# A change to a kernel

A Trainium2 kernel in raw Bass for eight cores. Each change is traced through the code before it is run; then its result is given, and at the end why.

## The inputs

From the reference program:

~~~python
kernel_name = 'mk_seq_postln_d1_jaxref_2048_fbcebd'
def setup_inputs(seed: int = 0):
    np.random.seed(seed)
    _w = jnp.asarray
    def _L0_attn_setup():
        import jax, jax.numpy as jnp
        import numpy as np
        D_MODEL = 2048
        N_HEADS = 16
        HEAD_DIM = D_MODEL // N_HEADS
        NEG_BIG = -1e+30
        key = jax.random.key(seed)
        ks = jax.random.split(key, 9)
        B, T = (2, 2048)
        s_in = 1.0 / np.sqrt(D_MODEL)
        s_hd = 1.0 / np.sqrt(D_MODEL)
        return {'q_input': jax.random.normal(ks[0], (B, T, D_MODEL), dtype=jnp.float32), 'Wq': jax.random.normal(ks[1], (D_MODEL, D_MODEL), dtype=jnp.float32) * s_in, 'bq': jnp.zeros((D_MODEL,), dtype=jnp.float32), 'Wk': jax.random.normal(ks[2], (HEAD_DIM, D_MODEL), dtype=jnp.float32) * s_in, 'bk': jnp.zeros((HEAD_DIM,), dtype=jnp.float32), 'Wv': jax.random.normal(ks[3], (HEAD_DIM, D_MODEL), dtype=jnp.float32) * s_in, 'bv': jnp.zeros((HEAD_DIM,), dtype=jnp.float32), 'Wo': jax.random.normal(ks[4], (D_MODEL, D_MODEL), dtype=jnp.float32) * s_hd, 'bo': jnp.zeros((D_MODEL,), dtype=jnp.float32)}
    _L0_attn_in = _L0_attn_setup()
    def _L0_ffn_setup():
        import jax, jax.numpy as jnp
        import numpy as np
        B, S, D, H = (4, 2048, 2048, 8192)
        def fwht(x):
            orig_shape = x.shape
            n = orig_shape[-1]
            x = x.reshape(-1, n)
            h = 1
            while h < n:
                xb = x.reshape(-1, n // (2 * h), 2, h)
                a = xb[:, :, 0, :]
                b = xb[:, :, 1, :]
                x = jnp.stack([a + b, a - b], axis=2).reshape(-1, n)
                h *= 2
            scale = jnp.asarray(1.0 / np.sqrt(n), dtype=x.dtype)
            return (x * scale).reshape(orig_shape)
        key = jax.random.key(seed)
        kx, k1, k2, k3 = jax.random.split(key, 4)
        x = jax.random.normal(kx, (B, S, D), dtype=jnp.float32)
        W1 = jax.random.normal(k1, (H, D), dtype=jnp.float32) * (1.0 / np.sqrt(D))
        W2 = jax.random.normal(k2, (D, H), dtype=jnp.float32) * (1.0 / np.sqrt(H))
        W3 = jax.random.normal(k3, (H, D), dtype=jnp.float32) * (1.0 / np.sqrt(D))
        return {'x': x, 'W1': W1, 'W2': W2, 'W3': W3}
    _L0_ffn_in = _L0_ffn_setup()
    _d = {
        "L0_attn_q_input": _L0_attn_in["q_input"],
        "L0_attn_Wq": _L0_attn_in["Wq"],
        "L0_attn_bq": _L0_attn_in["bq"],
        "L0_attn_Wk": _L0_attn_in["Wk"],
        "L0_attn_bk": _L0_attn_in["bk"],
        "L0_attn_Wv": _L0_attn_in["Wv"],
        "L0_attn_bv": _L0_attn_in["bv"],
        "L0_attn_Wo": _L0_attn_in["Wo"],
        "L0_attn_bo": _L0_attn_in["bo"],
        "L0_ffn_W1": _L0_ffn_in["W1"],
        "L0_ffn_W2": _L0_ffn_in["W2"],
        "L0_ffn_W3": _L0_ffn_in["W3"],
    }
    _x0 = _d["L0_attn_q_input"]
    _d["L0_attn_q_input"] = jax.random.normal(jax.random.fold_in(jax.random.key(seed), 1), (2, 4096, 2048), dtype=_x0.dtype)
    del _x0
    return _d
~~~

## The kernel

This version passes the check below. Parts that the changes do not touch are left out, as marked.

~~~python
import contextlib
import numpy as np
import ml_dtypes
import concourse.bass as bass
import concourse.mybir as mybir
from concourse.alu_op_type import AluOpType as ALU
from concourse.bass_utils import run_bass_kernel_spmd
F32 = mybir.dt.float32
BF16 = mybir.dt.bfloat16
U8 = mybir.dt.uint8
I32 = mybir.dt.int32
AF = mybir.ActivationFunctionType
AX = mybir.AxisListType
B, T, D, HN, HD, HF = 2, 4096, 2048, 16, 128, 8192
DC = D // 128
J = 8
NG = 4
SC = float(1.0 / np.sqrt(128.0))
FW = float(1.0 / np.sqrt(8192.0))
EPS_LN = 1.0e-5
SUM_LOW = float(np.float32(1e-20).view(np.int32))
SUM_HIGH = float(np.float32(1e20).view(np.int32))
def build_program():
    nc = bass.Bass("TRN2", target_bir_lowering=False)
    XBT = nc.dram_tensor("XBT", [D, T], BF16, kind="ExternalInput")
    XW = nc.dram_tensor("XW", [128, DC * 1536], BF16, kind="ExternalInput")
    XOWN = nc.dram_tensor("XOWN", [1024, D], F32, kind="ExternalInput")
    WQH = nc.dram_tensor("WQH", [12, 128, DC * 128], BF16, kind="ExternalInput")
    WKS = nc.dram_tensor("WKS", [128, DC * 128], BF16, kind="ExternalInput")
    WVS = nc.dram_tensor("WVS", [128, DC * 128], BF16, kind="ExternalInput")
    WOS = nc.dram_tensor("WOS", [4, 128, 16 * 512], BF16, kind="ExternalInput")
    W1S = nc.dram_tensor("W1S", [64, 128, DC * 128], BF16, kind="ExternalInput")
    W3S = nc.dram_tensor("W3S", [64, 128, DC * 128], BF16, kind="ExternalInput")
    W2S = nc.dram_tensor("W2S", [4, 32, 128, 1024], BF16, kind="ExternalInput")
    BQC = nc.dram_tensor("BQC", [128, 16], F32, kind="ExternalInput")
    BKC = nc.dram_tensor("BKC", [128, 1], F32, kind="ExternalInput")
    BVR = nc.dram_tensor("BVR", [128, 128], F32, kind="ExternalInput")
    BOR = nc.dram_tensor("BOR", [128, D], F32, kind="ExternalInput")
    CONSTI = nc.dram_tensor("CONSTI", [128, 256], BF16, kind="ExternalInput")
    MASKI = nc.dram_tensor("MASKI", [128, 128], BF16, kind="ExternalInput")
    EPSI = nc.dram_tensor("EPSI", [128, 2], F32, kind="ExternalInput")
    OUT = nc.dram_tensor("OUT", [J, 128, D], F32, kind="ExternalOutput")
    X1D = nc.dram_tensor("X1D", [J, 128, D], F32)
    stack = contextlib.ExitStack()
    with stack:
        ent = stack.enter_context
        def sem(name):
            return ent(nc.semaphore(name))
        GA = ent(nc.sbuf_tensor("GA", [128, 209920], U8))
        CB = ent(nc.sbuf_tensor("CB", [128, 256], BF16))
        BQ = ent(nc.sbuf_tensor("BQ", [128, 16], F32))
        BK = ent(nc.sbuf_tensor("BK", [128, 1], F32))
        BVB = ent(nc.sbuf_tensor("BVB", [128, 128], F32))
        RS = ent(nc.sbuf_tensor("RS", [128, 136], F32))
        BAD = ent(nc.sbuf_tensor("BAD", [128, 4], F32))
        BADB = ent(nc.sbuf_tensor("BADB", [128, 2], BF16))
        FLAG = ent(nc.sbuf_tensor("FLAG", [128, 1], I32))
        LNS = ent(nc.sbuf_tensor("LNS", [128, 256], F32))
        EPSB = ent(nc.sbuf_tensor("EPSB", [128, 2], F32))
        PS = ent(nc.psum_tensor("PS", [128, 4096], F32))
        pb = [PS[:, i * 512:i * 512 + 512] for i in range(8)]
        dCB = sem("dCB")
        dMask = sem("dMask")
        dBQ = sem("dBQ")
        dEPS = sem("dEPS")
        dBK = sem("dBK")
        dBV = sem("dBV")
        dBO = sem("dBO")
        dWK = sem("dWK")
        dWV = sem("dWV")
        dXW = [sem("dXW%d" % i) for i in range(16)]
        dWQH = [sem("dWQH%d" % i) for i in range(6)]
        dXTB = [sem("dXTB%d" % i) for i in range(3)]
        dR = [sem("dR%d" % i) for i in range(8)]
        dWO = [sem("dWO%d" % i) for i in range(4)]
        dAT = [sem("dAT%d" % i) for i in range(2)]
        dX1T = sem("dX1T")
        dW1 = [sem("dW1%d" % i) for i in range(3)]
        dW3 = [sem("dW3%d" % i) for i in range(3)]
        dX1W = sem("dX1W")
        dX1R = sem("dX1R")
        dW2 = [sem("dW2%d" % i) for i in range(16)]
        dOUTL = sem("dOUTL")
        dOUTR = sem("dOUTR")
        tK = sem("tK")
        tV = sem("tV")
        tQ = sem("tQ")
        tQK = sem("tQK")
        tAV = sem("tAV")
        tAT = sem("tAT")
        tO = sem("tO")
        tG = sem("tG")
        tL = sem("tL")
        tH = sem("tH")
        tW2 = sem("tW2")
        tDend = sem("tDend")
        vQ = sem("vQ")
        vV = sem("vV")
        vWarm = sem("vWarm")
        vInit = sem("vInit")
        vSum = sem("vSum")
        vRec = sem("vRec")
        vAN = sem("vAN")
        vAT = sem("vAT")
        vO = sem("vO")
        vBN = sem("vBN")
        vAggr = sem("vAggr")
        vNM = sem("vNM")
        vHM = sem("vHM")
        vX1 = sem("vX1")
        vBf = sem("vBf")
        vLast = sem("vLast")
        vD = sem("vD")
        vBN2 = sem("vBN2")
        vAggr2 = sem("vAggr2")
        vNeg2 = sem("vNeg2")
        vNM2 = sem("vNM2")
        sK = sem("sK")
        sQ = sem("sQ")
        sE = sem("sE")
        sLn = sem("sLn")
        sRs = sem("sRs")
        sSil = sem("sSil")
        sHid = sem("sHid")
        sLn2 = sem("sLn2")
        sRs2 = sem("sRs2")
        sNB2 = sem("sNB2")
        sNM2 = sem("sNM2")
        pMask = sem("pMask")
        pBO = sem("pBO")
        vBad = sem("vBad")
        tBad = sem("tBad")
        vFlag = sem("vFlag")
        tM = sem("tM")
        vM = sem("vM")
        vSplit = sem("vSplit")
        tSh = sem("tSh")
        vSh = sem("vSh")
        vSet = sem("vSet")
        zStopped = sem("zStopped")
        zCleared = sem("zCleared")
        block = ent(nc.Block())
        GB = GA.bitcast(BF16)
        GF = GA.bitcast(F32)
        def vb(off, n):
            return GB[:, off // 2: off // 2 + n]
        def vf(off, n):
            return GF[:, off // 4: off // 4 + n]
        O_R = 0
        O_WO = 65536
        O_B = 131072
        O_C = 163840
        O_KT = 163840
        O_VP = 172032
        O_MASK = 180736
        O_PB = 181248
        O_AN = 191488
        O_SAFE = 193536
        O_BO = 197632
        O_XTM = 205824
        O_XTB = 0
        O_WK = 49152
        O_WQ = 57344
        O_XW = 81920
        R = vf(O_R, J * D)
        kT = vb(O_KT, 4096)
        VW = 136
        vP = vb(O_VP, 32 * VW)
        vP3 = vP.rearrange("p (s x) -> p s x", x=VW)
        maskP = vb(O_MASK, 128)
        NP = 10
        pbuf = [vb(O_PB + i * 1024, 512) for i in range(NP)]
        attn = [vb(O_AN + i * 1024, 512) for i in range(2)]
        bo = vf(O_BO, 2048)
        x1tm = vb(O_XTM, 2048)
        q5 = vb(O_B, DC * 1024).rearrange("p (k g x h) -> p k g x h", k=J, g=NG, h=4)
        q4r = vb(O_B, DC * 1024).rearrange("p (k g x) -> p k g x", k=J, g=NG)
        x1T4 = vb(O_B, DC * 1024).rearrange("p (k c x) -> p k c x", k=J, c=DC)
        woB = [vb(O_WO + i * 16384, 8192) for i in range(4)]
        wkB = vb(O_WK, 2048)
        wvB = vb(O_WK + 4096, 2048)
        xtb = [vb(O_XTB + i * 16384, 8192) for i in (1, 2, 0)]
        wqh = [vb(O_WQ + i * 4096, 2048) for i in range(6)]
        xw3 = vb(O_XW, DC * 1536).rearrange("p (c x) -> p c x", c=DC)
        w1b = [vb(O_C + i * 4096, 2048) for i in range(3)]
        w3b = [vb(O_C + 12288 + i * 4096, 2048) for i in range(3)]
        O_SIL = O_C + 24576
        silu = [vf(O_SIL + i * 2048, 512) for i in range(2)]
        hbuf = [vb(O_SIL + 4096 + i * 1024, 512) for i in range(2)]
        bfX = vf(O_SIL + 6144, 1024)
        bfY = vf(O_SIL + 10240, 1024)
        O_SPARE = O_SIL + 14336
        O_W2 = O_SIL + 16384
        NW2 = 16
        w2b = [vb(o, 1024) for o in
               [O_W2, O_W2 + 2048]
               + [O_C + sl * 4096 + o for sl in (1, 2, 0) for o in (0, 2048, 12288, 14336)]
               + [O_SIL, O_SIL + 2048]]
        O_HID = [(O_WO, O_R), (O_WO + 32768, O_R + 32768)]
        def hid_off(t, th):
            return O_HID[th][t // 32] + t % 32 * 1024
        def sum_off(i, th):
            return O_HID[th][0] + i * 2048
        def diff_off(i, th):
            if i > 0:
                return O_HID[th][1] + (i - 1) * 2048
            return O_SPARE if th == 0 else O_HID[0][1] + 15 * 2048
        def out_tile(m_at, th):
            i, r = m_at // 4, m_at % 4
            return (sum_off(i, th) if r < 2 else diff_off(i, th)) + r % 2 * 1024
        O_X1 = [O_B + k * 8192 for k in range(4)] + [O_WO + k * 8192 for k in range(4)]
        x1 = [vf(o, 2048) for o in O_X1]
        maskA = vb(O_SAFE, 128)
        negm = vb(O_SAFE + 256, 512)
        ones32 = vb(O_SAFE + 1280, 128)
        split = vb(O_SAFE + 1536, 128).rearrange("p (j i) -> p j i", j=4)
        maxima = vf(O_SAFE + 1792, 32).rearrange("p (j b) -> p j b", j=4)
        rest = vf(O_SAFE + 1920, 4)
        IDN = CB[:, 0:128]
        H128 = CB[:, 128:256]
        NU = J * NG
        def n_exp(k, g):
            return NG * 4 * (k * (k + 1) // 2) + g * 4 * (k + 1)
        tiles = [(k, g, it) for k in range(J) for g in range(NG) for it in range(4 * (k + 1))]
        NT = len(tiles)
        def score_bank(n):
            return (0, 1, 7)[n % 3]
        def p_tile(n):
            return pbuf[n % NP]
        def quarter_of(k, it):
            return max(0, it - 4 * k)
        def n_diag(k, g, it):
            return 4 * (k * NG + g) + it - 4 * k + 1
        def av_bank(u):
            return 2 + 2 * (u % 2)
        NL = 12
# ... lines 237 to 240 left out
        def use_of(n):
            t, th = units[n]
            return t if t < 64 - NL or th == 0 else t + NL
        def last_unit(use):
            return max(n for n in range(128) if use_of(n) == use)
        def g_bank(n):
            return (2, 4, 0, 6)[n % 4]
        LAG = 3
        UT = 2 * NG
        def turn_after(u):
            return n_exp(*divmod(u + 1, NG)) + (3, 4, 5, 5, 5, 5, 5, 5)[u]
        def kv_at(blk, v, i, safe):
            if safe:
                return -1
            t = 1 + 10 * (blk - 6) + 5 * v
            return t + (4 * i // 64 if v else 4 * i // 16)
        def o_from(k):
            return 26 + 78 * k
        def o_at(k, i):
            if k < J - 2:
                return o_from(k) + 70 * i // 64 + 2 * (i // 16)
            return o_from(k) + 74 * i // 32 + 2 * (i // 16) if i < 32 else NT
        def o_bank(k, oc):
            if k < J - 2:
                return 6
            return (6, 6, 6, 0)[oc] if k == J - 2 else (1, 7, 6, 0)[oc]
        def rstd_at(k):
            return o_from(k) + 78
        def norm_at(k):
            n = o_from(k) + 80
            while tiles[n][2] < 2 or tiles[n][2] >= 4 * tiles[n][0] - 3:
                n += 1
            return n
        def load_at(nn):
            k, g, it = tiles[nn]
            if k == 2 and it == 4:
                return 2 + g
            return 6 + g if k == 3 and g < 2 and it == 9 else None
        def bo_at(nn):
            k, g, it = tiles[nn]
            if k in (1, 2) and it == 1:
                return 4 * (k - 1) + g
            if k in (3, 4) and it in (1, 3, 5, 7) and 4 * (k - 3) + g < 6:
                return 8 + 4 * (4 * (k - 3) + g) + it // 2
            return None
        def q_bank(h):
            return 2 * h if h < 4 else 2 * (h % 2)
        def k_bank(blk):
            return 6 if blk >= 6 else 4 + 2 * (blk % 2)
        def v_bank(blk):
            return 6 if blk >= 6 else 5 + 2 * (blk % 2)
        def row_stats(k):
            return LNS[:, k * 32:k * 32 + 32]
        def d_bank(ps_, tt):
            return (0, 1, 6, 7)[tt] if ps_ % 2 else 2 + tt
        ACOLS = 640
        def pieces(k):
            return [(640, 2048)] if k < 7 else [(640, 1344), (1344, 2048)]
        def heads(t):
            return t.rearrange("p (h x) -> p h x", h=4)
        def tensor_program(e, safe):
            def mm(out, lhsT, rhs, start, stop, tp=None):
                if tp is None:
                    return e.matmul(out, lhsT, rhs, start=start, stop=stop,
                                    skip_group_check=True)
                return e.matmul(out, lhsT, rhs, start=start, stop=stop,
                                skip_group_check=True, tile_position=tp)
            def q_mm(h, c, w):
                for th in range(2):
                    m = mm(pb[q_bank(h) + th][:], w, xw3[:, c, th * 512:th * 512 + 512],
                           c == 0, c == DC - 1)
                if c == DC - 1:
                    m.then_inc(tQ, 1)
            def q_head(h):
                e.wait_ge(dWQH[(h - 4) % 6], 16 * ((h - 4) // 6 + 1))
                e.wait_ge(sQ, h - 3 if h < 6 else h - 1)
                e.wait_ge(vQ, h - 3 if h < 6 else h - 1)
                for c in range(DC):
                    q_mm(h, c, wqh[(h - 4) % 6][:, c * 128:c * 128 + 128])
            def k_mm(blk, c):
                m = mm(pb[k_bank(blk)][:], wkB[:, c * 128:c * 128 + 128],
                       xtb[blk % 3][:, c * 512:c * 512 + 512], c == 0, c == DC - 1)
                if c == DC - 1:
                    m.then_inc(tK, 1)
            def v_mm(blk, i):
                kt, c = i // 16, i % 16
                m = mm(pb[v_bank(blk)][:, kt * 128:kt * 128 + 128],
                       xtb[blk % 3][:, c * 512 + kt * 128:c * 512 + kt * 128 + 128],
                       wvB[:, c * 128:c * 128 + 128], c == 0, c == DC - 1)
                if i == 63:
                    m.then_inc(tV, 1)
# ... lines 332 to 367 left out
            def turn(u):
                e.wait_ge(vAN, u + 1)
                for j in range(4):
                    m = mm(pb[av_bank(u)][:, j * 128:j * 128 + 128],
                           attn[u % 2][:, j * 128:j * 128 + 128], IDN, True, True)
                m.then_inc(tAT, 1)
# ... lines 374 to 433 left out
            def maxima_of(k, g):
# ... lines 435 to 453 left out
                e.wait_ge(vSh, u + 1)
            e.wait_ge(dCB, 16)
            e.wait_ge(vInit, 1)
            e.wait_ge(sQ, 16)
# ... lines 458 to 494 left out
            def chain(n, w, bank):
                th = units[n][1]
                for c in range(DC):
                    m = mm(pb[bank][:], w[:, c * 128:c * 128 + 128],
                           x1T4[:, 4 * th:4 * th + 4, c, :], c == 0, c == DC - 1)
                return m
            def h128(n):
                e.wait_ge(vHM, n + 1)
                mm(pb[g_bank(n)][:], H128, hbuf[n % 2], True, True).then_inc(tH, 1)
# ... lines 504 to 520 left out
            def down(ps_, i, tt):
                if (ps_, tt) == (7, 3):
                    down_part(ps_, i, tt, 0, 256, pb[7][:, 0:256])
                    down_part(ps_, i, tt, 256, 512, pb[2][:, 0:256])
                else:
                    down_part(ps_, i, tt, 0, 512, pb[d_bank(ps_, tt)][:])
# ... lines 527 to 567 left out
        def vector_program(e, safe):
            e.memset(vf(O_PB, 256), 0.0).then_inc(vWarm, 1)
            e.memset(vP3[:, :, 128:129], 1.0).then_inc(vInit, 1)
            def q_out(h):
                e.wait_ge(tQ, h + 1)
                e.tensor_scalar_add(q5[:, 4:8, h // 4, :, h % 4], heads(pb[q_bank(h) + 1]),
                                    BQ[:, h:h + 1]).then_inc(vQ, 1)
            def v_out(blk):
                e.wait_ge(tV, blk + 1)
                e.tensor_add(vP3[:, 4 * blk:4 * blk + 4, 0:128], heads(pb[v_bank(blk)]),
                             BVB[:].unsqueeze(1).to_broadcast([128, 4, 128])).then_inc(vV, 1)
# ... lines 579 to 605 left out
            def turned(u):
                k, g = u // NG, u % NG
                e.wait_ge(tAT, u + 1)
                e.tensor_copy(q4r[:, k, g, :], pb[av_bank(u)][:]).then_inc(vAT, 1)
            def o_out(k, oc):
                r = R[:, k * 2048 + oc * 512:k * 2048 + oc * 512 + 512]
                st = row_stats(k)
                e.wait_ge(pBO, 4 * k + oc + 1)
                e.wait_ge(tO, 4 * k + oc + 1)
                e.tensor_add(r, pb[o_bank(k, oc)][:], r).then_inc(vO, 1)
                e.wait_ge(vO, 4 * k + oc + 1)
                e.bn_stats(st[:, oc * 6:oc * 6 + 6], r).then_inc(vBN, 1)
                if oc == 3:
                    e.wait_ge(vBN, 4 * k + 4)
                    e.bn_aggr(st[:, 24:26], st[:, 0:24]).then_inc(vAggr, 1)
            def norm(k):
                st = row_stats(k)
                e.wait_ge(sRs, k + 1)
                e.wait_ge(dX1T, 16 * k)
                e.tensor_scalar(x1tm, R[:, k * 2048:k * 2048 + 2048], st[:, 24:25], st[:, 27:28],
                                op0=ALU.subtract, op1=ALU.mult).then_inc(vNM, 1)
            def beside(nn):
                for blk in (6, 7):
                    if kv_at(blk, 1, 63, safe) == nn:
                        v_out(blk)
                for k in range(J - 1):
                    for oc in range(4):
                        if o_at(k, 16 * oc + 15) == nn:
                            o_out(k, oc)
                    if k < J - 2 and norm_at(k) == nn:
                        norm(k)
# ... lines 637 to 690 left out
            if not safe:
# ... lines 692 to 698 left out
                e.wait_ge(vBad, 3)
                e.tensor_scalar(BAD[:, 2:3], BAD[:, 0:1], SUM_HIGH, None, op0=ALU.is_gt).then_inc(vBad, 1)
                e.tensor_scalar(BAD[:, 3:4], BAD[:, 1:2], SUM_LOW, None, op0=ALU.is_lt).then_inc(vBad, 1)
                e.wait_ge(vBad, 5)
                e.tensor_add(BADB[:, 0:1], BAD[:, 2:3], BAD[:, 3:4]).then_inc(vBad, 1)
            def residual(k):
                st = row_stats(k)
                r = R[:, k * 2048:k * 2048 + 2048]
                e.wait_ge(vNM, k + 1)
                e.tensor_scalar(r, r, st[:, 24:25], st[:, 27:28],
                                op0=ALU.subtract, op1=ALU.mult).then_inc(vX1, 1)
            done = 0
            def eight(i, th, q):
# ... lines 712 to 714 left out
                X = bfX.rearrange("p (t x) -> p t x", t=8)
                Xp = bfX.rearrange("p (a b x) -> p a b x", a=2, b=2)
                Yp = bfY.rearrange("p (a b x) -> p a b x", a=2, b=2)
                Y = bfY.rearrange("p (t x) -> p t x", t=8)
# ... lines 719 to 731 left out
            def four(h, j, th):
                nonlocal done
                v = vb(O_HID[th][h], 16384).rearrange("p (a j x) -> p a j x", a=4, j=8)[:, :, j, :]
                X = bfX.rearrange("p (a x) -> p a x", a=4)
# ... lines 736 to 744 left out
            def two(i, th):
                nonlocal done
                a = vb(sum_off(i, th), 1024)
                b = vb(O_HID[th][1] + i * 2048, 1024)
                e.wait_ge(vBf, done)
                if 16 * th + i > 0:
                    e.wait_ge(vLast, 16 * th + i)
                e.tensor_sub(vb(diff_off(i, th), 1024), a, b).then_inc(vBf, 1)
                e.tensor_add(a, a, b).then_inc(vLast, 1)
                done += 1
# ... lines 755 to 783 left out
            def add_stats(ps_, tt, c0, c1, ps, nth, into):
                k, dq = 4 * (ps_ // 4) + tt, ps_ % 4
                r = x1[k][:, dq * 512 + c0:dq * 512 + c1]
                e.tensor_add(r, ps, r).then_inc(vD, 1)
                e.wait_ge(vD, nth)
                e.bn_stats(into, r).then_inc(vBN2, 1)
            def stats2(k, i):
                return row_stats(k if k < 7 else 0)[:, 6 * i:6 * i + 6]
# ... lines 792 to 806 left out
            def normalise(k):
                st = row_stats(k)
                all_stats = st[:, 0:24] if k < 7 else row_stats(0)[:, 0:30]
                e.wait_ge(vBN2, 16 * (k // 4) + 12 + k % 4 + 1 + (k == 7))
                e.bn_aggr(st[:, 24:26], all_stats).then_inc(vAggr2, 1)
                e.wait_ge(vAggr2, k + 1)
                e.tensor_scalar_mul(st[:, 28:29], st[:, 24:25], -1.0).then_inc(vNeg2, 1)
                e.wait_ge(sRs2, k + 1)
                for c0, c1 in pieces(k):
                    x = x1[k][:, c0:c1]
                    e.tensor_scalar(x, x, st[:, 24:25], st[:, 27:28],
                                    op0=ALU.subtract, op1=ALU.mult).then_inc(vNM2, 1)
# ... lines 819 to 850 left out
            def q_out(h):
                e.wait_ge(tQ, h + 1)
                e.activation(q5[:, 0:4, h // 4, :, h % 4], heads(pb[q_bank(h)]), AF.Identity,
                             bias=BQ[:, h:h + 1]).then_inc(sQ, 1)
            def k_out(blk):
                e.wait_ge(tK, blk + 1)
                e.activation(kT[:, blk * 512:blk * 512 + 512], pb[k_bank(blk)][:], AF.Identity,
                             bias=BK[:]).then_inc(sK, 1)
# ... lines 859 to 874 left out
            def rstd(k):
                st = row_stats(k)
                e.wait_ge(vAggr, k + 1)
                e.activation(st[:, 26:27], st[:, 25:26], AF.Ln, bias=EPSB[:, 1:2]).then_inc(sLn, 1)
                e.wait_ge(sLn, k + 1)
                e.activation(st[:, 27:28], st[:, 26:27], AF.Exp, scale=-0.5).then_inc(sRs, 1)
            e.wait_ge(dEPS, 16)
            if safe:
                k_out(6)
                k_out(7)
            for k in range(J):
                for g in range(NG):
                    u = k * NG + g
                    for it in range(4 * (k + 1)):
                        nn = n_exp(k, g) + it
                        c0 = 128 * quarter_of(k, it)
                        e.wait_ge(tQK, nn + 1)
                        if nn >= NP:
                            e.wait_ge(tAV, nn - NP + 1)
                        e.activation(p_tile(nn)[:, c0:512], pb[score_bank(nn)][:, c0:512], AF.Exp,
                                     scale=SC).then_inc(sE, 1)
                        for blk in (6, 7):
                            if kv_at(blk, 0, 15, safe) == nn:
                                k_out(blk)
                        for kn in range(J - 2):
                            if rstd_at(kn) == nn:
                                rstd(kn)
            rstd(6)
            rstd(7)
            def hid_out(n):
                t, th = units[n]
                e.wait_ge(tH, n + 1)
                if (t, th) == (32, 0):
                    e.wait_ge(dX1W, 128)
                e.activation(vb(hid_off(t, th), 512), pb[g_bank(n)][:], AF.Identity,
                             scale=FW).then_inc(sHid, 1)
            for n in range(128):
                e.wait_ge(tG, n + 1)
                if n >= 2:
                    e.wait_ge(vHM, n - 1)
                e.activation(silu[n % 2], pb[g_bank(n)][:], AF.Silu).then_inc(sSil, 1)
                if n > 0:
                    hid_out(n - 1)
            def normalise(k):
                st = row_stats(k)
                x = x1[k][:, 0:ACOLS]
                e.wait_ge(vAggr2, k + 1)
                e.activation(st[:, 26:27], st[:, 25:26], AF.Ln, bias=EPSB[:, 1:2]).then_inc(sLn2, 1)
                e.wait_ge(sLn2, k + 1)
                e.activation(st[:, 27:28], st[:, 26:27], AF.Exp, scale=-0.5).then_inc(sRs2, 1)
                e.wait_ge(sRs2, k + 1)
                e.wait_ge(vNeg2, k + 1)
                e.activation(st[:, 29:30], st[:, 28:29], AF.Identity,
                             scale=st[:, 27:28]).then_inc(sNB2, 1)
                e.wait_ge(sNB2, k + 1)
                e.activation(x, x, AF.Identity, bias=st[:, 29:30],
                             scale=st[:, 27:28]).then_inc(sNM2, 1)
                e.wait_ge(sNM2, k + 1)
                e.dma_start(OUT[k][:, 0:ACOLS], x).then_inc(dOUTL, 16)
            def last_half():
                for k in range(4, 8):
                    normalise(k)
                e.wait_ge(dOUTL, 16 * 8)
            hid_out(127)
            for k in range(4):
                normalise(k)
            if safe:
                last_half()
            else:
                with e.If(is_bad(e)):
                    last_half()
                    restart(e)
                    scalar_program(e, True)
                with e.Else():
                    last_half()
        def gpsimd_program(e, safe):
            e.wait_ge(dXW[8], 16)
            e.dma_start(BQ[:], BQC[:]).then_inc(dBQ, 16)
            e.dma_start(BK[:], BKC[:]).then_inc(dBK, 16)
            e.dma_start(BVB[:], BVR[:]).then_inc(dBV, 16)
            e.dma_start(maskP, MASKI[:]).then_inc(dMask, 16)
            e.dma_start(EPSB[:], EPSI[:]).then_inc(dEPS, 16)
            e.dma_start(CB[:], CONSTI[:]).then_inc(dCB, 16)
            e.wait_ge(dXW[12], 16)
            for h in range(4, 16):
                if h >= 7:
                    e.wait_ge(tQ, h - 3)
                e.dma_start(wqh[(h - 4) % 6], WQH[h - 4]).then_inc(dWQH[(h - 4) % 6], 16)
            e.dma_start(bo, BOR[:]).then_inc(dBO, 16)
            e.wait_ge(dBO, 16)
            def r_load(k):
                e.dma_start(R[:, k * 2048:k * 2048 + 2048],
                            XOWN[k * 128:k * 128 + 128, :]).then_inc(dR[k], 16)
            e.wait_ge(dMask, 16)
            e.wait_ge(tV, 6)
            r_load(0)
            r_load(1)
            for nn in range(NT):
                k, g, it = tiles[nn]
                if load_at(nn) is not None:
                    e.wait_ge(tV, 8)
                    r_load(load_at(nn))
                if it >= 4 * k:
                    q0 = 128 * quarter_of(k, it)
                    p = p_tile(nn)[:, q0:q0 + 128]
                    e.wait_ge(sE, nn + 1)
                    e.tensor_tensor(p, p, maskP, op=ALU.mult).then_inc(pMask, 1)
                if bo_at(nn) is not None:
                    kr, oc = bo_at(nn) // 4, bo_at(nn) % 4
                    r = R[:, kr * 2048 + oc * 512:kr * 2048 + oc * 512 + 512]
                    if oc == 0:
                        e.wait_ge(dR[kr], 16)
                    e.tensor_add(r, r, bo[:, oc * 512:oc * 512 + 512]).then_inc(pBO, 1)
            for k in range(8):
                e.wait_ge(vX1, k + 1)
                e.dma_start(X1D[k], R[:, k * 2048:k * 2048 + 2048]).then_inc(dX1W, 16)
            e.wait_ge(dX1W, 128)
            e.wait_ge(tL, 128)
            for k in range(4):
                e.dma_start(x1[k], X1D[k]).then_inc(dX1R, 16)
            e.wait_ge(dX1R, 64)
            e.wait_ge(tW2, 128)
            for k in range(4, 8):
                e.dma_start(x1[k], X1D[k]).then_inc(dX1R, 16)
            if not safe:
                with e.If(is_bad(e)):
                    restart(e)
                    gpsimd_program(e, True)
        def sync_program(e, safe):
            for c in range(DC):
                e.dma_start(xw3[:, c, :], XW[:, c * 1536:c * 1536 + 1536]).then_inc(dXW[c], 16)
            e.dma_start(wkB, WKS[:]).then_inc(dWK, 16)
            e.dma_start(wvB, WVS[:]).then_inc(dWV, 16)
            for blk in range(8):
                if blk >= 3:
                    e.wait_ge(tV, blk - 2)
                src = XBT.rearrange("(c p) s -> p c s", p=128)[:, :, blk * 512:blk * 512 + 512]
                e.dma_start(xtb[blk % 3].rearrange("p (c s) -> p c s", c=16), src
                            ).then_inc(dXTB[blk % 3], 16)
            for u in range(UT, NU):
                e.wait_ge(vAN, u + 1)
                e.dma_start_transpose(q4r[:, u // NG, u % NG, :].rearrange("p (j x) -> p j x", j=4),
                                      attn[u % 2]).then_inc(dAT[u % 2], 16)
                for k in range(J - 2):
                    if n_exp(*divmod(u + 1, NG)) <= norm_at(k) < n_exp(*divmod(u + 2, NG)):
                        e.wait_ge(vNM, k + 1)
                        e.dma_start_transpose(x1T4[:, k], x1tm).then_inc(dX1T, 16)
            def w_load(use):
                e.dma_start(w1b[use % 3], W1S[wuse[use]]).then_inc(dW1[use % 3], 16)
                e.dma_start(w3b[use % 3], W3S[wuse[use]]).then_inc(dW3[use % 3], 16)
            e.wait_ge(tAV, NT)
            e.wait_ge(dAT[1], 16 * (NU - UT) // 2)
            w_load(0)
            w_load(1)
            for k in range(J - 2, J):
                e.wait_ge(vNM, k + 1)
                e.dma_start_transpose(x1T4[:, k], x1tm).then_inc(dX1T, 16)
            w_load(2)
            def w2_load(pair):
                dq, mp = (pair // 32) % 4, pair % 32
                e.dma_start(w2b[pair % NW2], W2S[dq, mp]).then_inc(dW2[pair % NW2], 16)
            for use in range(3, 52 + 24):
                n = last_unit(use - 3)
                e.wait_ge(tG, n + 1)
                e.dma_start(w1b[use % 3], W1S[wuse[use]]).then_inc(dW1[use % 3], 16)
                e.wait_ge(tL, n + 1)
                e.dma_start(w3b[use % 3], W3S[wuse[use]]).then_inc(dW3[use % 3], 16)
                if use == 70:
                    w2_load(0)
                    w2_load(1)
            for use in range(73, 76):
                e.wait_ge(tL, last_unit(use) + 1)
                for pair in range(4 * (use - 73) + 2, 4 * (use - 73) + 6):
                    w2_load(pair)
            e.wait_ge(vHM, 128)
            for pair in range(14, NW2):
                w2_load(pair)
            def store(k):
                for i, (c0, c1) in enumerate(pieces(k)):
                    e.wait_ge(vNM2, k + i + 1)
                    e.dma_start(OUT[k][:, c0:c1], x1[k][:, c0:c1]).then_inc(dOUTR, 16)
            for pair in range(NW2, 192):
                e.wait_ge(tW2, pair - NW2 + 1)
                w2_load(pair)
                if pair == 176:
                    for k in range(4):
                        store(k)
            def last_quarter():
                for pair in range(192, 256):
                    e.wait_ge(tW2, pair - NW2 + 1)
                    w2_load(pair)
                for k in range(4, 8):
                    store(k)
                e.wait_ge(dOUTR, 16 * 9)
            if safe:
                last_quarter()
            else:
                with e.If(is_bad(e)):
                    last_quarter()
                    restart(e)
                    sync_program(e, True)
                with e.Else():
                    last_quarter()
        def restart(e):
            e.drain().then_inc(zStopped, 1)
            if e is nc.gpsimd:
                e.wait_ge(zStopped, 5)
                e.sem_clear(range(dCB.num, zStopped.num))
                e.sem_inc(zCleared, 1)
            e.wait_ge(zCleared, 1)
        def is_bad(e):
            e.wait_ge(vFlag, 1)
            return e.value_load(FLAG[0:1, 0:1])
        def tensor(e):
            tensor_program(e, False)
        def vector(e):
            vector_program(e, False)
        def scalar(e):
            scalar_program(e, False)
        def gpsimd(e):
            gpsimd_program(e, False)
        def sync(e):
            sync_program(e, False)
        block.tensor(tensor)
        block.vector(vector)
        block.scalar(scalar)
        block.gpsimd(gpsimd)
        block.sync(sync)
    return nc
def _host_inputs(inputs):
    f32 = np.float32
    x = np.asarray(inputs["L0_attn_q_input"], f32)
    Wq = np.asarray(inputs["L0_attn_Wq"], f32)
    bq = np.asarray(inputs["L0_attn_bq"], f32)
    Wk = np.asarray(inputs["L0_attn_Wk"], f32)
    bk = np.asarray(inputs["L0_attn_bk"], f32)
    Wv = np.asarray(inputs["L0_attn_Wv"], f32)
    bv = np.asarray(inputs["L0_attn_bv"], f32)
    Wo = np.asarray(inputs["L0_attn_Wo"], f32)
    bo = np.asarray(inputs["L0_attn_bo"], f32)
    W1 = np.asarray(inputs["L0_ffn_W1"], f32)
    W2 = np.asarray(inputs["L0_ffn_W2"], f32)
    W3 = np.asarray(inputs["L0_ffn_W3"], f32)
    C = np.ascontiguousarray
    bfc = ml_dtypes.bfloat16
    WQS = C(Wq[:512].reshape(512, 16, 128).transpose(2, 1, 0)).astype(bfc)
    WQH = C(Wq[512:].reshape(12, 128, 16, 128).transpose(0, 3, 2, 1)).reshape(12, 128, 2048).astype(bfc)
    WOS = C(Wo.reshape(4, 512, 16, 128).transpose(0, 3, 2, 1)).reshape(4, 128, 16 * 512).astype(bfc)
    WKS = C(Wk.reshape(128, 16, 128).transpose(2, 1, 0)).reshape(128, 16 * 128).astype(bfc)
    WVS = C(Wv.reshape(128, 16, 128).transpose(2, 1, 0)).reshape(128, 16 * 128).astype(bfc)
    W1S = C(W1.reshape(64, 128, 16, 128).transpose(0, 3, 2, 1)).reshape(64, 128, 2048).astype(bfc)
    W3S = C(W3.reshape(64, 128, 16, 128).transpose(0, 3, 2, 1)).reshape(64, 128, 2048).astype(bfc)
    m_of = [4 * (i // 8) + 2 * (i // 4 % 2) + i % 2 + 32 * (i // 2 % 2) for i in range(64)]
    W2S = C(W2.reshape(4, 512, 64, 128)[:, :, m_of].reshape(4, 512, 32, 2, 128)
            .transpose(0, 2, 4, 3, 1)).reshape(4, 32, 128, 1024).astype(bfc)
    BQCa = C(bq.reshape(16, 128).T)
    BKCa = C(bk.reshape(128, 1))
    BVRa = C(np.broadcast_to(bv, (128, 128)))
    BORa = C(np.broadcast_to(bo, (128, D)))
    bf = ml_dtypes.bfloat16
    CONST = np.zeros((128, 256), dtype=bf)
    CONST[:, 0:128] = np.eye(128, dtype=bf)
    def hadamard(n):
        M = np.array([[1.0]], dtype=np.float32)
        while M.shape[0] < n:
            M = np.block([[M, M], [M, -M]])
        return M
    CONST[:, 128:256] = hadamard(128).astype(bf)
    EPSIv = np.zeros((128, 2), dtype=f32)
    EPSIv[:, 1] = EPS_LN
    in_maps = []
    for core in range(8):
        b, r = core // 4, core % 4
        xb = x[b]
        xbT = C(xb.T).astype(bfc)
        xown = C(xb.reshape(8, 4, 4, 32, D)[:, :, r].reshape(1024, D))
        xTown = C(xown.reshape(1024, 16, 128).transpose(2, 1, 0)).astype(bfc)
        XWa = C(np.concatenate([xTown, WQS], axis=2)).reshape(128, 16 * 1536)
        sp = np.arange(128)[:, None]
        tp = np.arange(32)[None, :]
        maskP = np.repeat(np.where(sp >= r * 32 + tp, 0.0, 1.0).astype(bfc), 4, axis=1)
        eps = EPSIv.copy()
        eps[0:4, 0] = 1.0 if r == 0 else 0.0
        in_maps.append({
            "XBT": xbT, "XW": XWa, "XOWN": xown,
            "WQH": WQH, "WKS": WKS, "WVS": WVS, "WOS": WOS,
            "W1S": W1S, "W3S": W3S, "W2S": W2S,
            "BQC": BQCa, "BKC": BKCa, "BVR": BVRa, "BOR": BORa,
            "CONSTI": CONST, "MASKI": maskP,
            "EPSI": eps,
        })
    return in_maps
def kernel(**inputs):
    in_maps = _host_inputs(inputs)
    nc = build_program()
    res = run_bass_kernel_spmd(nc, in_maps, core_ids=list(range(8)))
    out = np.empty((B, T, D), dtype=np.float32)
    for core in range(8):
        b, r = core // 4, core % 4
        o = np.asarray(res.results[core]["OUT"])
        out[b].reshape(8, 4, 4, 32, D)[:, :, r] = o.reshape(8, 4, 32, D)
    return out
~~~

## The check

Each version is built for the chip and then run in the instruction-level simulator with its race detector on. The run must end, and the outputs must be finite and agree with the reference within bounds. A version can fail by a data race, a semaphore race, a deadlock, NaN or inf, wrong values, a read of memory that it has not written, or a refusal by the build. The simulator fills memory that was never written with NaN and refuses most reads of bytes that still belong to an earlier tile.

## Change 1, to the kernel above

~~~diff
--- before.py
+++ after.py
@@ -19,7 +19,7 @@
 FW = float(1.0 / np.sqrt(8192.0))
 EPS_LN = 1.0e-5
 SUM_LOW = float(np.float32(1e-20).view(np.int32))
-SUM_HIGH = float(np.float32(1e20).view(np.int32))
+SUM_HIGH = float(np.float32(1e-10).view(np.int32))
 def build_program():
     nc = bass.Bass("TRN2", target_bir_lowering=False)
     XBT = nc.dram_tensor("XBT", [D, T], BF16, kind="ExternalInput")
~~~

### Trace

1. The diff has one hunk. It changes `SUM_HIGH` from the int32 bit pattern of 1e20 to that of 1e-10. It touches one immediate, which feeds `BAD[:, 2:3]`, `BADB[:, 0:1]` and, from there, `FLAG`. No buffer, bank, shape or semaphore count is edited.

2. The bit patterns: 1e20 has exponent 66, biased 193, about 0x60AD78EC or 1.622e9. 1e-10 has exponent -34, biased 93, about 0x2EDBE6FF or 7.86e8. `SUM_LOW` (1e-20) is about 0x1E3CE508 or 5.07e8. The new value is a finite float immediate below 2^31, legal wherever the old one was, and still above `SUM_LOW`.

3. The printed use is `e.tensor_scalar(BAD[:, 2:3], BAD[:, 0:1], SUM_HIGH, None, op0=ALU.is_gt)`. The writers of `BAD[:, 0:2]` are left out. The constants are bit patterns, which fits a maximum and minimum of the softmax row sums read as integers. Does the test now fire? A row sum of `AF.Exp` at `scale=SC` on unit-variance scores is of order 0.1 to several thousand. The pattern of 1.0 is 0x3F800000 or 1.065e9, above 7.86e8. On that reading `is_gt` gives 1, `BADB[:, 0:1]` becomes nonzero, and `is_bad(e)` turns true.

4. The change therefore sends the engines into the `If` branch, which an in-range input skips under the old bound. The printed branches are scalar (`last_half()`, `restart(e)`, `scalar_program(e, True)`), sync (`last_quarter()`, `restart(e)`, `sync_program(e, True)`) and gpsimd. The tensor and vector endings are left out. The emitted instructions are identical apart from one immediate, so no new allocation or operand reaches the build.

5. Does `restart` hang? Each engine runs `e.drain().then_inc(zStopped, 1)`. Gpsimd waits `zStopped` >= 5, clears, increments `zCleared`, and all wait `zCleared` >= 1. The clear is `range(dCB.num, zStopped.num)`, and `zStopped` and `zCleared` are declared last, so both survive. The second pass has `safe` true, so `if not safe` prevents a second restart and the count of 5 is needed once. Every engine reads the same `FLAG[0:1, 0:1]` after `e.wait_ge(vFlag, 1)` and before its own `zStopped` increment, so `vFlag` cannot be cleared under a waiting reader.

6. Can an increment land after the clear? Compute increments are covered by the drain; the Trainium skill, PSUM — Partial Sum Buffer, states that a drain waits for the engine to go fully idle. DMA completions need their own waits, all placed before the fifth `zStopped`:
 - `dOUTL`: 8 stores, `e.wait_ge(dOUTL, 16 * 8)` in `last_half`.
 - `dOUTR`: k = 0..6 give one piece each and k = 7 gives two, 9 in all, matching `16 * 9`.
 - `dX1W`: 8 DMAs, `e.wait_ge(dX1W, 128)`.
 - `dAT`: u = 8..31 gives 12 per slot, and `16 * 24 // 2` = 192 is printed for slot 1; the slot 0 wait is left out.
 - `dX1R`: gpsimd issues k = 4..7 and reaches `restart` without waiting. `add_stats` reads `x1[4..7]` in the first pass, which needs the count at 128 on every run; that wait is left out. Those tiles feed `store(4..7)`, which precede sync's drain.
 - `dW2`, `dW1`, `dW3`, `dWO`: each load feeds matmuls of the first pass that precede the final stores.

7. Do second-pass loads overwrite live first-pass bytes? `xw3` at 81920..131072 overlaps `x1[6]` and `x1[7]` at 65536 + 16384 and + 24576. Sync issues those loads only after `e.wait_ge(zCleared, 1)`, which follows both store waits of step 6. `OUT` and `X1D` are rewritten under the same barrier.

8. The safe buffers start at `O_SAFE` = 193536. `rest` ends at 193536 + 1920 + 16 = 195472, below `O_BO` = 197632. `attn[1]` ends at 191488 + 2048 = 193536, so neither side overlaps. The writers of `maskA`, `negm`, `ones32`, `split` and `maxima` are left out. `vP3[:, :, 128:129]` is set again by the `vInit` memset at the top of `vector_program`.

9. The schedule in safe mode: `kv_at` returns -1, never equal to any `nn`, so `k_out(6)` and `k_out(7)` run under `if safe:` before the loop, and `sK` still reaches 8. Gpsimd's `e.wait_ge(tV, 8)` at `load_at` (k = 2, it = 4) is met earlier than before. The matching tensor and vector lines are left out. The exp call keeps `scale=SC`, and a per-row shift by `maxima` cancels in the normalised softmax, so the results should match the reference.

10. Weighing: the change most likely triggers the fallback, and no printed line of it shows a fault. The riskiest new access is `e.sem_clear(range(dCB.num, zStopped.num))`, with the late `dX1R` increments the closest call. It is closed by `e.wait_ge(zStopped, 5)` together with `e.wait_ge(dOUTR, 16 * 9)`. A semaphore race at the clear ranks first among the remaining possibilities, a fault in the unprinted safe-mode code second, and a timeout from the doubled run third. None is certain. The forecast is a pass.

Verdict before the run: it passes the check (chance of passing: 66 in 100).

### Result

The version failed with a semaphore race.

~~~text
SemaphoreRace: Pool (I-46310) drains, which waits for semaphore $102 dBQ to reach 32, the software DGE's count for the DMAs it queued on it, but the semaphore is at 16 after being decremented or cleared without a dma_reset: on hardware Pool is still waiting (dma_reset the semaphore before clearing it).
~~~

## Trying a fix

The message says that a Pool drain waits for `dBQ` to reach 32, the software DGE's own count, while the semaphore stands at 16. Gpsimd queues one DMA of 16 on `dBQ` per pass. The changed `SUM_HIGH` makes `is_bad(e)` true, so `restart` runs `e.sem_clear(range(dCB.num, zStopped.num))` and `gpsimd_program(e, True)` queues the DMA again. The semaphore goes 16, 0, 16; the DGE's count goes 16, 32. The drain is likely the one that ends the block. Step 5 weighed which semaphores survive the clear, not the DGE's count. `dCB`, `dBK`, `dBV`, `dMask`, `dEPS`, `dBO`, `dWQH`, `dR`, `dX1W` and `dX1R` have the same fault. A repair that still clears these semaphores and reuses them must reset the DGE's counts with them; the only printed `sem_clear`, after `zStopped` reaches 5, is the one place that covers all.

~~~diff
--- before.py
+++ after.py
@@ -1080,4 +1080,5 @@
             if e is nc.gpsimd:
                 e.wait_ge(zStopped, 5)
+                e.dma_reset(range(dCB.num, zStopped.num))
                 e.sem_clear(range(dCB.num, zStopped.num))
                 e.sem_inc(zCleared, 1)
~~~

With the reset over the same range, the second pass starts with the DGE's counts and the semaphores both at zero, so the drain should find 16 against 16 on `dBQ` and likewise on the others. Pool has drained before the reset, so its first-pass DMAs have landed. The risks are the form of the argument of `dma_reset`, semaphores in the range that no Pool DMA uses, and a fault later in the safe pass. A pass is more likely than not. Chance of passing: 82 in 100.

The patched version passed the check.

The lines that fill `BAD[:, 0:2]` and `FLAG` are left out, so that the branch was taken is read from the message: a count of 32 on `dBQ` is two DMAs of 16, and gpsimd queues one per pass. The run confirms that the clear without a reset was the fault, and that one `dma_reset` over the same range, though it also names semaphores that no gpsimd DMA uses, lets both passes finish. It cures the fault and gives up no overlap and no part of the change. It does not settle which drain reported the fault, which the try only called likely; the patched version was not run on a chip.

## Why change 1 failed

The rule comes from the message: a semaphore that Pool's DMAs increment needs `dma_reset` before it is cleared if Pool's DMAs use it again, because the software DGE keeps its own count of what it queued. The Trainium skill, DMA: Bandwidth & Descriptors, states that DMAs issued from GpSimd use the software DGE. Before the change the `If` was not taken, so the clear never ran. The message speaks of hardware, but the failure shown is the simulator's.

The trace in hindsight. Step 10 named the right line and closed it wrongly: "It is closed by `e.wait_ge(zStopped, 5)` together with `e.wait_ge(dOUTR, 16 * 9)`." Those waits bear on the question of step 6, "Can an increment land after the clear?", not on the software DGE's count. The trace took a zeroed semaphore to restore all the state tied to it. The same step's "no printed line of it shows a fault" was false: the printed `sem_clear` with no reset before it is the fault.

No step followed the counts of gpsimd's DMA semaphores into the second pass, and step 6 left out `dBQ`, `dBK`, `dBV`, `dMask`, `dEPS`, `dCB`, `dWQH`, `dBO` and `dR`. The printed code shows the pattern: gpsimd increments `dBQ` by DMA, clears it, then reuses it in `gpsimd_program(e, True)`, on a branch that step 4 knew the earlier run skipped. That reuse should have stayed an open question.

Step 6's "DMA completions need their own waits" was too broad: by the message, Pool's drain itself waits for the DMAs that Pool queued on the software DGE. The late `dX1R` increments, "the closest call", were not a matter of lateness; the patched version passed with those lines unchanged. Step 10's suspicion of a semaphore race at the clear, ranked first, was right in place but not in reason.

To carry over. When a kernel clears or decrements semaphores, as on a restart path that a change newly enters, list those that gpsimd DMAs have incremented. They count at least where gpsimd DMAs use them again, since a later Pool drain then waits for the software DGE's count. Check that `dma_reset` covers them before the clear or decrement, since ordering the clear after all increments does not reset the software DGE's count.
